# A change to a kernel

A Trainium2 kernel in Tile. Each change is traced through the code before it is run; then its result is given, and at the end why.

## The inputs

The reference program's inputs, by name, type and shape:

~~~text
x: float32 [4, 512, 64, 64]
L0_conv_wq: float32 [128, 512]
L0_conv_bq: float32 [128]
L0_conv_wk: float32 [128, 512]
L0_conv_bk: float32 [128]
L0_conv_wv: float32 [128, 512]
L0_conv_bv: float32 [128]
L0_conv_wo: float32 [512, 128]
L0_conv_bo: float32 [512]
L1_conv_W1: float32 [128, 512]
L1_conv_s1: float32 [128]
L1_conv_b1: float32 [128]
L1_conv_Wr: float32 [32, 128]
L1_conv_sr: float32 [32]
L1_conv_br: float32 [32]
L1_conv_Ws: float32 [392, 32]
L1_conv_bs: float32 [392]
L1_conv_W3: float32 [512, 128]
L1_conv_s3: float32 [512]
L1_conv_b3: float32 [512]
~~~

## The kernel

This version passes the check below.

~~~python
from contextlib import ExitStack
import concourse.bass as bass
import concourse.tile as tile
from concourse import mybir
from concourse._compat import with_exitstack
from concourse.masks import make_identity
F32 = mybir.dt.float32
AF = mybir.ActivationFunctionType
ALU = mybir.AluOpType
AX = mybir.AxisListType
B, C, H, W = 4, 512, 64, 64
N = H * W
P = 128
CT = C // P
CH = 512
NCH = N // CH
RW = CH // W
HF = 256
NHF = N // HF
QU = 1024
K = 7
PAD = 3
NTAP = K * K
GC = 16
G = P // GC
CR = 32
NSLOT = (NTAP + 3) // 4
O_WK, O_WV, O_WQ, O_WO, O_W1, O_W3 = (i * 512 for i in range(6))
O_WP = 6 * 512
O_WT = O_WP + P
O_WR = O_WT + NTAP * G
O_WS = O_WR + P
NWT = O_WS + NSLOT * P
V_BQ, V_BK, V_S1, V_B1, V_SR, V_BR = range(6)
V_BO, V_S3, V_B3 = 6, 10, 14
V_BS = 18
V_BV = V_BS + NTAP
V_BVC = V_BV + P
V_SP, V_BP = V_BVC + 1, V_BVC + 2
NVEC = V_BVC + 3
UR = 4
NT = UR // 2
SR = UR + K - 2
WP = W + 2 * PAD
DXA = 4
TAPS_A_US = 0.70
PE_COLUMN = 0.43 / 256
DVE_OP, POOL_OP = 0.7, 1.28
COPY_US, X_US, PIX_US, LAND_US = (5.9, 4.4), 3.8, 1.5, 3.0
SAFE = (1e-30, 1e20)
@with_exitstack
def fast_path(
    ctx: ExitStack,
    tc: tile.TileContext,
    x: bass.AP,
    wts: bass.AP,
    vecs: bass.AP,
    out: bass.AP,
    verdict,
):
    nc = tc.nc
    def pool(name, bufs, **kw):
        return ctx.enter_context(tc.tile_pool(name=name, bufs=bufs, **kw))
    const = pool("const", 1)
    xpool = pool("x", 6)
    kvpool = pool("kv", 1)
    ptpool = pool("pt", 5)
    sapool = pool("sa", 2)
    sbpool = pool("sb", 1)
    redpool = pool("red", 3)
    work1 = pool("work1", 1)
    work2 = pool("work2", 2)
    prods = pool("prods", 7)
    scratch = pool("scratch", 1, space=bass.MemoryType.DRAM)
    ps = pool("ps", 2, space=bass.MemoryType.PSUM)
    ps1 = pool("ps1", 1, space=bass.MemoryType.PSUM)
    wt = const.tile([P, O_WR], F32, name="wt")
    vec = const.tile([P, NVEC], F32, name="vec")
    ones = const.tile([P, P], F32, name="ones")
    ident = const.tile([P, P], F32, name="ident")
    rls = const.tile([B * NCH, CH], F32, name="rls")
    zero = const.tile([WP, PAD, P], F32, name="zero")
    pix = [
        scratch.tile([H + 2 * PAD, WP, P], F32, tag=f"pix{i}", name=f"pix{i}") for i in range(2)
    ]
    x_r = x.rearrange("b (t p) n -> b p t n", p=P)
    out_r = out.rearrange("b (t p) n -> b p t n", p=P)
    finishing, closing, taps = [], [], []
    pe = 0.0
    due, seen = 0.0, 0.0
    free = {"dve": 0.0, "pool": 0.0, "dma": 0.0}
    tail = []
    reds, sums_c = {}, {}
    pending, loaded = [], {}
    spare = [2, 1]
    def until(us):
        while pe < us and not tail:
            yield "wait"
    def pe_us(us):
        nonlocal pe
        pe += us
    def takes(engine, us):
        free[engine] = max(free[engine], pe) + us
        return free[engine]
    def load_x(kind, b, c):
        xt = xpool.tile([P, CT, CH], F32, tag="x", name=f"{kind}_{b}_{c}")
        takes("dma", X_US)
        nc.sync.dma_start(xt, x_r[b, :, :, c * CH : (c + 1) * CH])
        return xt
    nc.sync.dma_start(wt[:, :O_WQ], wts[:, :O_WQ])
    nc.scalar.dma_start(vec, vecs)
    xa = {(0, c): load_x("xa", 0, c) for c in range(2)}
    xb = {}
    nc.scalar.dma_start(wt[:, O_WQ:], wts[:, O_WQ:O_WR])
    nc.gpsimd.memset(ones, 1.0)
    make_identity(nc, ident)
    nc.gpsimd.memset(zero, 0.0)
    def w_slice(off, t):
        return wt[:, off + t * P : off + (t + 1) * P]
    def v1(i):
        return vec[:, i : i + 1]
    def mm(o, lhsT, rhs, start=True, stop=True, shared=1):
        pe_us(rhs.free_size() * PE_COLUMN / shared)
        nc.tensor.matmul(o, lhsT=lhsT, rhs=rhs, start=start, stop=stop)
    def step(queue, n):
        while n and queue:
            try:
                if next(queue[0]) == "wait":
                    return False
                n -= 1
            except StopIteration:
                queue.pop(0)
        return not n
    def pace():
        nonlocal due, seen
        due, seen = min(due + TAPS_A_US * (pe - seen), 10), pe
        for _ in range(2):
            if due < 1 or not step(taps, 1):
                break
            due -= 1
    def pump():
        for task in list(pending):
            b, u, part, written = task
            if not spare[part]:
                continue
            pending.remove(task)
            spare[part] -= 1
            dx, n = ((0, DXA), (DXA, K - DXA))[part]
            copies = (sapool, sbpool)[part].tile(
                [P, SR, n, P], F32, tag="s", name=f"copies_{b}_{u}_{part}"
            )
            for h in range(2):
                rows = pix[b % 2][UR * u + h : UR * u + h + SR, dx : dx + W, :]
                windows = bass.AP(
                    tensor=rows.tensor, offset=rows.offset, ap=[[P, W], [WP * P, SR], [1, n * P]]
                )
                nc.sync.dma_start(
                    copies[h * W : (h + 1) * W].rearrange("p r x c -> p r (x c)"), windows
                )
            free["dma"] = max(free["dma"], written)
            loaded[b, u, part] = copies, takes("dma", COPY_US[part]) + LAND_US
    def chores():
        step(finishing, 1)
        step(closing, 1)
        pace()
    def involution(b, u):
        i, red = u % 2, reds[b, u // 2]
        yield from until(free["dve"] + 0.5)
        pw = ps1.tile([P, NT, CH], F32, tag="w", name=f"pw_{b}_{u}")
        for t in range(NT):
            rows = slice(t * (P // NT), t * (P // NT) + CR + 1)
            pixels = slice((i * NT + t) * P, (i * NT + t + 1) * P)
            mm(
                pw[:, t, : NTAP * G], red[rows, pixels], wt[rows, O_WT : O_WT + NTAP * G],
                shared=2,
            )
        yield from until(pe + 0.5)
        acc = work2.tile([P, NT, 2, P], F32, tag="acc", name=f"acc_{b}_{u}")
        last_row = K * (K - 1) * G
        first = True
        for part, dxs in enumerate((range(DXA), range(DXA, K))):
            copies, landed = loaded.pop((b, u, part))
            ops = [(dx, dy, 2, (dx * (K - 1) + dy) * G) for dx in dxs for dy in range(0, K - 1, 2)]
            ops += [(dx, K - 1, min(2, dxs.stop - dx), last_row + dx * G) for dx in dxs[::2]]
            for dx, dy, n, col in ops:
                while not tail and (
                    pe < landed or free["dve"] > pe + 3.0 or free["pool"] > pe + 6.0
                ):
                    yield "wait"
                free["pool"] = max(free["pool"], takes("dve", DVE_OP))
                takes("pool", POOL_OP)
                prod = acc
                if not first:
                    prod = prods.tile([P, NT, 2, P], F32, tag="prod", name=f"prod_{b}_{u}_{col}")
                x0 = dx - dxs.start
                if dy < K - 1:
                    image = copies[:, dy : dy + UR, x0, :].rearrange("p (t d) c -> p t d c", t=NT)
                else:
                    image = copies[:, dy : dy + UR - 1 : 2, x0 : x0 + n, :]
                weights = pw[:, :, col : col + n * G].unsqueeze(3)
                nc.vector.tensor_tensor(
                    prod[:, :, :n, :].rearrange("p t d (g c) -> p t d g c", g=G),
                    image.rearrange("p t d (g c) -> p t d g c", g=G),
                    weights.broadcast_to([P, NT, n * G, GC])
                    .rearrange("p t (d g) c -> p t d g c", d=n),
                    ALU.mult,
                )
                if not first:
                    nc.gpsimd.tensor_tensor(
                        acc[:, :, :n, :], acc[:, :, :n, :], prod[:, :, :n, :], ALU.add
                    )
                first = False
                yield
            spare[part] += 1
            pump()
        nc.gpsimd.tensor_tensor(acc[:, :, 0, :], acc[:, :, 0, :], acc[:, :, 1, :], ALU.add)
        closing.append(turn_unit(b, u, acc, takes("pool", POOL_OP / 2)))
    def turn_unit(b, u, acc, done):
        c, i = divmod(u, 2)
        yield from until(done + 2.0)
        if i == 0:
            sums_c[b, c] = work1.tile([P, CH], F32, tag="accT", name=f"accT_{b}_{c}")
        pa = ps.tile([P, NT, P], F32, tag="mm", name=f"pa_{b}_{u}")
        for t in range(NT):
            nc.tensor.transpose(pa[:, t, :], acc[:, t, 0, :], ident)
        pe_us(0.25)
        n = NT * P
        nc.scalar.copy(sums_c[b, c][:, i * n : (i + 1) * n], pa.rearrange("p t c -> p (t c)"))
        yield
        if i:
            closing.append(close_chunk(b, c, sums_c.pop((b, c))))
    def close_chunk(b, c, acc):
        xt = xb[b, c]
        yield
        for t in range(CT):
            py = ps.tile([P, CH], F32, tag="mm", name=f"py_{b}_{c}_{t}")
            mm(py, w_slice(O_W3, t), acc)
            takes("dve", DVE_OP)
            nc.vector.scalar_tensor_tensor(
                xt[:, t, :], py, v1(V_S3 + t), xt[:, t, :], ALU.mult, ALU.add
            )
            for _ in range(2):
                yield
        takes("dma", X_US)
        nc.sync.dma_start(out_r[b, :, :, c * CH : (c + 1) * CH], xt)
        del xb[b, c]
    def keys_values(b):
        kt = kvpool.tile([P, N], F32, tag="k", name=f"k_{b}")
        vT = kvpool.tile([P, N // P, P], F32, tag="v", name=f"v_{b}")
        def turn(c, vs):
            pvt = ps1.tile([P, 4, P], F32, tag="acc", name=f"pvt_{b}_{c}")
            for j in range(4):
                nc.tensor.transpose(pvt[:, j, :], vs[:, j * P : (j + 1) * P], ident)
            pe_us(0.5)
            nc.scalar.copy(vT[:, 4 * c : 4 * c + 4, :], pvt)
        last = None
        for c in range(NCH):
            if c + 1 < NCH and (b, c + 1) not in xa:
                xa[b, c + 1] = load_x("xa", b, c + 1)
            if c == NCH - 3:
                xb[b, 0] = load_x("xb", b, 0)
            if b < 2 and c == 4:
                for rows in (slice(0, PAD), slice(PAD + H, None)):
                    nc.sync.dma_start(pix[b][rows].rearrange("r w c -> w r c"), zero)
                for cols in (slice(0, PAD), slice(PAD + W, None)):
                    nc.sync.dma_start(pix[b][PAD : PAD + H, cols, :], zero[:H])
            xt = xa.pop((b, c))
            pk = ps.tile([P, CH], F32, tag="s", name=f"pk_{b}_{c}")
            for t in range(CT):
                mm(pk, w_slice(O_WK, t), xt[:, t, :], t == 0, t == CT - 1)
                if t % 2:
                    chores()
            nc.scalar.activation(
                kt[:, c * CH : (c + 1) * CH], pk, AF.Identity, bias=v1(V_BK)
            )
            if last is not None:
                turn(c - 1, last)
            pv = ps1.tile([P, CH], F32, tag="po", name=f"pv_{b}_{c}")
            for t in range(CT):
                mm(pv, w_slice(O_WV, t), xt[:, t, :], t == 0, t == CT - 1)
                if t % 2:
                    chores()
            last = work2.tile([P, CH], F32, tag="q", name=f"vs_{b}_{c}")
            nc.scalar.copy(last, pv)
        turn(NCH - 1, last)
        return kt, vT
    def queries(b, c):
        xt = xb[b, c]
        pq = ps.tile([P, CH], F32, tag="mm", name=f"pq_{b}_{c}")
        for t in range(CT):
            mm(pq, w_slice(O_WQ, t), xt[:, t, :], t == 0, t == CT - 1)
        q = work2.tile([P, CH], F32, tag="q", name=f"q_{b}_{c}")
        nc.scalar.activation(q, pq, AF.Identity, bias=v1(V_BQ))
        return q
    def finish_chunk(b, c, po, sums):
        xt = xb[b, c]
        on = work2.tile([P, CH], F32, tag="on", name=f"on_{b}_{c}")
        nc.scalar.copy(on, po)
        for _ in range(3):
            yield
        pl = ps.tile([P, CH], F32, tag="mm", name=f"pl_{b}_{c}")
        mm(pl, ones, sums)
        rl = work1.tile([P, CH], F32, tag="rl", name=f"rl_{b}_{c}")
        for i in range(4):
            yield
            cols = slice(i * P, (i + 1) * P)
            takes("dve", 0.9)
            nc.vector.reciprocal(rl[:, cols], pl[:, cols])
        nc.sync.dma_start(rls[b * NCH + c : b * NCH + c + 1, :], rl[:1, :])
        takes("dve", DVE_OP)
        nc.vector.tensor_tensor(on, on, rl, ALU.mult)
        for _ in range(5):
            yield
        for t in range(CT):
            pw = ps.tile([P, CH], F32, tag="mm", name=f"pwo_{b}_{c}_{t}")
            mm(pw, w_slice(O_WO, t), on)
            takes("dve", DVE_OP)
            nc.vector.scalar_tensor_tensor(
                xt[:, t, :], pw, bo[:, t : t + 1], xt[:, t, :], ALU.add, ALU.add
            )
            yield
            if t != 1:
                yield
        p1 = ps.tile([P, CH], F32, tag="mm", name=f"p1_{b}_{c}")
        for t in range(CT):
            mm(p1, w_slice(O_W1, t), xt[:, t, :], t == 0, t == CT - 1)
            if t == 1:
                yield
        o1 = work1.tile([P, CH], F32, tag="o1", name=f"o1_{b}_{c}")
        nc.scalar.activation(o1, p1, AF.Relu, bias=v1(V_B1), scale=v1(V_S1))
        for t in range(CT):
            nc.scalar.activation(xt[:, t, :], xt[:, t, :], AF.Identity, bias=v1(V_B3 + t))
            if t % 2:
                yield
        pp = ps.tile([P, CH // P, P], F32, tag="mm", name=f"pp_{b}_{c}")
        for t in range(CH // P):
            nc.tensor.transpose(pp[:, t, :], o1[:, t * P : (t + 1) * P], ident)
        pe_us(0.5)
        o1t = work1.tile([P, CH // P, P], F32, tag="o1t", name=f"o1t_{b}_{c}")
        nc.scalar.copy(o1t, pp)
        for h in range(2):
            row = PAD + c * RW + h
            nc.sync.dma_start(
                pix[b % 2][row : row + RW - 1 : 2, PAD : PAD + W, :].rearrange("r w c -> w r c"),
                o1t[h * W : (h + 1) * W],
            )
        written = takes("dma", PIX_US) + LAND_US
        pr = ps.tile([P, CH], F32, tag="mm", name=f"pr_{b}_{c}")
        mm(pr, w_slice(O_WP, 0), o1)
        red = redpool.tile([P, CH], F32, tag="red", name=f"red_{b}_{c}")
        nc.scalar.activation(red, pr, AF.Relu, bias=v1(V_BP), scale=v1(V_SP))
        yield
        reds[b, c] = red
        for u in range(max(2 * c - 1, 0), 2 * c + 1 + (c == NCH - 1)):
            pending.extend((b, u, part, written) for part in range(2))
            taps.append(involution(b, u))
        pump()
    def attention(b, kt, vT):
        nj = N // P
        qs, pts, pos, paccs = {}, {}, {}, {}
        qs[0] = queries(b, 0)
        def score(n):
            c, j = divmod(n, nj)
            pss = ps.tile([P, CH], F32, tag="s", name=f"pss_{b}_{c}_{j}")
            mm(pss, kt[:, j * P : (j + 1) * P], qs[c])
            pt = ptpool.tile([P, CH], F32, tag="pt", name=f"pt_{b}_{c}_{j}")
            nc.scalar.activation(pt, pss, AF.Exp)
            pts[n] = pt
        score(0)
        score(1)
        for n in range(NCH * nj):
            c, j = divmod(n, nj)
            if j == 0:
                pos[c] = ps1.tile([P, CH], F32, tag="po", name=f"po_{b}_{c}")
                paccs[c] = ps1.tile([P, CH], F32, tag="acc", name=f"pacc_{b}_{c}")
            if j == 14 and c + 1 < NCH:
                xb[b, c + 1] = load_x("xb", b, c + 1)
            if j == 8 and c == NCH - 1 and b + 1 < B:
                for i in range(2):
                    xa[b + 1, i] = load_x("xa", b + 1, i)
            if j == nj - 8 and c + 1 < NCH:
                qs[c + 1] = queries(b, c + 1)
            if n + 2 < NCH * nj:
                score(n + 2)
            pt = pts.pop(n)
            mm(pos[c], vT[:, j, :], pt, j == 0, j == nj - 1)
            takes("dve", DVE_OP)
            if j == 0:
                nc.vector.tensor_copy(paccs[c], pt)
            elif j < nj - 1:
                nc.vector.tensor_tensor(paccs[c], paccs[c], pt, ALU.add)
            else:
                sums = work1.tile([P, CH], F32, tag="sums", name=f"sums_{b}_{c}")
                nc.vector.tensor_tensor(sums, paccs.pop(c), pt, ALU.add)
                f = finish_chunk(b, c, pos.pop(c), sums)
                next(f)
                finishing.append(f)
            chores()
    for b in range(B):
        kv = keys_values(b)
        if b == 0:
            pb = ps.tile([P, CT], F32, tag="mm", name="pb")
            for t in range(CT):
                mm(pb[:, t : t + 1], w_slice(O_WO, t), v1(V_BVC))
            bo = const.tile([P, CT], F32, name="bo")
            nc.vector.tensor_tensor(bo, pb, vec[:, V_BO : V_BO + CT], ALU.add)
        attention(b, *kv)
    tail.append(True)
    while finishing or closing or taps:
        step(finishing, 3)
        step(closing, 3)
        step(taps, 2)
    ok = const.tile([B * NCH, CH], F32, name="ok")
    nc.vector.tensor_scalar(ok, rls, SAFE[0], None, ALU.is_ge)
    nc.vector.scalar_tensor_tensor(ok, rls, SAFE[1], ok, ALU.is_le, ALU.mult)
    okr = const.tile([B * NCH, 1], F32, name="okr")
    nc.vector.tensor_reduce(okr, ok, AX.X, ALU.min)
    pn = ps.tile([1, 1], F32, tag="mm", name="pn")
    nc.tensor.matmul(pn, lhsT=okr, rhs=ones[: B * NCH, :1], start=True, stop=True)
    nc.vector.tensor_scalar(verdict, pn, float(B * NCH) - 0.5, None, ALU.is_lt)
@with_exitstack
def general_path(
    ctx: ExitStack,
    tc: tile.TileContext,
    x: bass.AP,
    wts: bass.AP,
    vecs: bass.AP,
    out: bass.AP,
):
    nc = tc.nc
    def pool(name, bufs, **kw):
        return ctx.enter_context(tc.tile_pool(name="g_" + name, bufs=bufs, **kw))
    const = pool("const", 1)
    xpool = pool("x", NCH)
    kvpool = pool("kv", 1)
    spool = pool("scores", 12)
    o1pool = pool("o1", 4)
    work2 = pool("work2", 2)
    work3 = pool("work3", 2)
    stat = pool("stat", 4)
    ps = pool("ps", 2, space=bass.MemoryType.PSUM)
    wt = const.tile([P, NWT], F32, name="g_wt")
    vec = const.tile([P, NVEC], F32, name="g_vec")
    ident = const.tile([P, P], F32, name="g_ident")
    ones = const.tile([P, P], F32, name="g_ones")
    x_r = x.rearrange("b (t p) n -> b p t n", p=P)
    out_r = out.rearrange("b (t p) n -> b p t n", p=P)
    def load_x(b, c):
        xt = xpool.tile([P, CT, CH], F32, tag="x", name=f"g_x_{b}_{c}")
        nc.sync.dma_start(xt, x_r[b, :, :, c * CH : (c + 1) * CH])
        return xt
    nc.sync.dma_start(wt[:, :O_WQ], wts[:, :O_WQ])
    nc.scalar.dma_start(vec, vecs)
    xs = {(0, c): load_x(0, c) for c in range(2)}
    nc.scalar.dma_start(wt[:, O_WQ:], wts[:, O_WQ:])
    xs.update({(0, c): load_x(0, c) for c in range(2, NCH)})
    make_identity(nc, ident)
    nc.gpsimd.memset(ones, 1.0)
    def w_slice(off, t):
        return wt[:, off + t * P : off + (t + 1) * P]
    def v1(i):
        return vec[:, i : i + 1]
    fillers = []
    def fill(n):
        while n and fillers:
            try:
                next(fillers[0])
                n -= 1
            except StopIteration:
                fillers.pop(0)
    def fill_all():
        while fillers:
            fill(1000)
    def involution(b, c, o1):
        xt = xs[b, c]
        pr = ps.tile([P, CH], F32, tag="mm", name=f"g_pr_{b}_{c}")
        nc.tensor.matmul(
            pr, lhsT=wt[:, O_WR : O_WR + P], rhs=o1[:, PAD : PAD + RW, PAD : PAD + W],
            start=True, stop=True,
        )
        red = work2.tile([P, CH], F32, tag="red", name=f"g_red_{b}_{c}")
        nc.scalar.activation(red, pr, AF.Relu, bias=v1(V_BR), scale=v1(V_SR))
        yield
        acc = work2.tile([P, RW, W], F32, tag="acc", name=f"g_acc_{b}_{c}")
        for tap in range(NTAP):
            r0 = CR * (tap % 4)
            dy, dx = divmod(tap, K)
            pw = ps.tile([P, RW, W], F32, tag="w", name=f"g_pw_{b}_{c}_{tap}")
            nc.tensor.matmul(
                pw.rearrange("p r w -> p (r w)"),
                lhsT=w_slice(O_WS, tap // 4)[r0 : r0 + CR, :],
                rhs=red[r0 : r0 + CR, :],
                start=True, stop=True,
            )
            prod = acc
            if tap:
                prod = work3.tile([P, RW, W], F32, tag="prod", name=f"g_prod_{b}_{c}_{tap}")
            nc.vector.scalar_tensor_tensor(
                prod, pw, v1(V_BS + tap), o1[:, dy : dy + RW, dx : dx + W], ALU.add, ALU.mult
            )
            if tap:
                nc.gpsimd.tensor_tensor(acc, acc, prod, ALU.add)
            yield
        for t in range(CT):
            py = ps.tile([P, CH], F32, tag="mm", name=f"g_py_{b}_{c}_{t}")
            nc.tensor.matmul(
                py, lhsT=w_slice(O_W3, t), rhs=acc.rearrange("p r w -> p (r w)"),
                start=True, stop=True,
            )
            nc.vector.scalar_tensor_tensor(
                xt[:, t, :], py, v1(V_S3 + t), xt[:, t, :], ALU.mult, ALU.add
            )
            nc.scalar.activation(xt[:, t, :], xt[:, t, :], AF.Identity, bias=v1(V_B3 + t))
            yield
        nc.sync.dma_start(out_r[b, :, :, c * CH : (c + 1) * CH], xt)
        del xs[b, c]
        if b + 1 < B:
            xs[b + 1, c] = load_x(b + 1, c)
    def keys_values(b):
        kt = kvpool.tile([P, N], F32, tag="k", name=f"g_k_{b}")
        vT = kvpool.tile([P, N // P, P], F32, tag="v", name=f"g_v_{b}")
        for c in range(NCH):
            while (b, c) not in xs:
                fill(1)
            xt = xs[b, c]
            pk = ps.tile([P, CH], F32, tag="s", name=f"g_pk_{b}_{c}")
            for t in range(CT):
                nc.tensor.matmul(
                    pk, lhsT=w_slice(O_WK, t), rhs=xt[:, t, :],
                    start=(t == 0), stop=(t == CT - 1),
                )
            nc.scalar.activation(
                kt[:, c * CH : (c + 1) * CH], pk, AF.Identity, bias=v1(V_BK)
            )
            pv = ps.tile([P, 4, P], F32, tag="pt", name=f"g_pv_{b}_{c}")
            for j in range(4):
                for t in range(CT):
                    nc.tensor.matmul(
                        pv[:, j, :], lhsT=xt[:, t, j * P : (j + 1) * P], rhs=w_slice(O_WV, t),
                        start=(t == 0), stop=(t == CT - 1),
                    )
                fill(5)
            nc.vector.tensor_tensor(
                vT[:, 4 * c : 4 * c + 4, :],
                pv,
                vec[:, V_BV : V_BV + P].unsqueeze(1).broadcast_to([P, 4, P]),
                ALU.add,
            )
        fill_all()
        return kt, vT
    def scores(b, h, kt, res):
        xt = xs[b, h // 2]
        x0 = (h % 2) * HF
        pq = ps.tile([P, HF], F32, tag="mm", name=f"g_pq_{b}_{h}")
        for t in range(CT):
            nc.tensor.matmul(
                pq, lhsT=w_slice(O_WQ, t), rhs=xt[:, t, x0 : x0 + HF],
                start=(t == 0), stop=(t == CT - 1),
            )
        q = work2.tile([P, HF], F32, tag="q", name=f"g_q_{b}_{h}")
        nc.scalar.activation(q, pq, AF.Identity, bias=v1(V_BQ))
        for i in range(2):
            mx = stat.tile([P, 8], F32, tag="mx", name=f"g_mx_{b}_{h}_{i}")
            tiles = []
            for n in range(N // 512):
                if n % 2 == 0:
                    st = spool.tile([P, QU], F32, tag="s", name=f"g_s_{b}_{h}_{i}_{n}")
                    tiles.append(st)
                pss = ps.tile([P, 512], F32, tag="s", name=f"g_pss_{b}_{h}_{i}_{n}")
                nc.tensor.matmul(
                    pss, lhsT=q[:, i * P : (i + 1) * P], rhs=kt[:, n * 512 : (n + 1) * 512],
                    start=True, stop=True,
                )
                nc.vector.tensor_scalar(
                    st[:, (n % 2) * 512 : (n % 2 + 1) * 512], pss, 1.0, None,
                    ALU.mult, ALU.max, accum_out=mx[:, n : n + 1],
                )
                if n < N // 512 - 1:
                    yield
            nmx = stat.tile([P, 1], F32, tag="nmx", name=f"g_nmx_{b}_{h}_{i}")
            nc.vector.tensor_reduce(nmx, mx, AX.X, ALU.max, negate=True)
            ls = stat.tile([P, 4], F32, tag="ls", name=f"g_ls_{b}_{h}_{i}")
            for u, st in enumerate(tiles):
                nc.scalar.activation(st, st, AF.Exp, bias=nmx, accum_out=ls[:, u : u + 1])
            l = stat.tile([P, 1], F32, tag="l", name=f"g_l_{b}_{h}_{i}")
            nc.vector.tensor_reduce(l, ls, AX.X, ALU.add)
            rl = stat.tile([P, 1], F32, tag="rl", name=f"g_rl_{b}_{h}_{i}")
            nc.vector.reciprocal(rl, l)
            diag = work2.tile([P, P], F32, tag="diag", name=f"g_diag_{b}_{h}_{i}")
            nc.vector.tensor_scalar(diag, ident, rl, None, ALU.mult)
            res["rows"].append(tiles)
            res["diag"].append(diag)
            yield
    def attend(b, h, vT, res, nxt):
        xt = xs[b, h // 2]
        x0 = (h % 2) * HF
        po = ps.tile([P, HF], F32, tag="mm", name=f"g_po_{b}_{h}")
        def step_transposes(s):
            ppt = ps.tile([P, 2, HF], F32, tag="pt", name=f"g_ppt_{b}_{h}_{s}")
            for jj in range(2):
                j = 2 * s + jj
                u, o = divmod(j * P, QU)
                for i in range(2):
                    nc.tensor.transpose(
                        ppt[:, jj, i * P : (i + 1) * P], res["rows"][i][u][:, o : o + P], ident
                    )
            pT = work3.tile([P, 2, HF], F32, tag="pT", name=f"g_pT_{b}_{h}_{s}")
            nc.scalar.copy(pT, ppt)
            return pT
        nsteps = N // (2 * P)
        pT = step_transposes(0)
        for s in range(nsteps):
            for _ in range(2 if s < 4 else 1):
                next(nxt, None)
            pT_next = step_transposes(s + 1) if s + 1 < nsteps else None
            for jj in range(2):
                j = 2 * s + jj
                nc.tensor.matmul(
                    po, lhsT=vT[:, j, :], rhs=pT[:, jj, :],
                    start=(j == 0), stop=(j == N // P - 1),
                )
            pT = pT_next
            fill(2)
        prl = ps.tile([P, HF], F32, tag="mm", name=f"g_prl_{b}_{h}")
        for i in range(2):
            nc.tensor.matmul(
                prl[:, i * P : (i + 1) * P], lhsT=ones, rhs=res["diag"][i], start=True, stop=True
            )
        rlb = work2.tile([P, HF], F32, tag="rlb", name=f"g_rlb_{b}_{h}")
        nc.scalar.copy(rlb, prl)
        on = work2.tile([P, HF], F32, tag="on", name=f"g_on_{b}_{h}")
        nc.vector.tensor_tensor(on, po, rlb, ALU.mult)
        for t2 in range(CT // 2):
            pw = ps.tile([P, 2, HF], F32, tag="mm", name=f"g_pwo_{b}_{h}_{t2}")
            for k in range(2):
                nc.tensor.matmul(
                    pw[:, k, :], lhsT=w_slice(O_WO, 2 * t2 + k), rhs=on, start=True, stop=True
                )
            for k in range(2):
                t = 2 * t2 + k
                nc.vector.scalar_tensor_tensor(
                    xt[:, t, x0 : x0 + HF], pw[:, k, :], v1(V_BO + t), xt[:, t, x0 : x0 + HF],
                    ALU.add, ALU.add,
                )
    def new_o1(b, c):
        o1 = o1pool.tile([P, RW + 2 * PAD, W + 2 * PAD], F32, tag="o1", name=f"g_o1_{b}_{c}")
        nc.gpsimd.memset(o1[:, :, :PAD], 0.0)
        nc.gpsimd.memset(o1[:, :, PAD + W :], 0.0)
        if c == 0:
            nc.gpsimd.memset(o1[:, :PAD, PAD : PAD + W], 0.0)
        if c == NCH - 1:
            nc.gpsimd.memset(o1[:, PAD + RW :, PAD : PAD + W], 0.0)
        return o1
    for b in range(B):
        kt, vT = keys_values(b)
        o1s = {0: new_o1(b, 0)}
        cur = {"rows": [], "diag": []}
        for _ in scores(b, 0, kt, cur):
            pass
        for h in range(NHF):
            nxt_res = {"rows": [], "diag": []}
            nxt = scores(b, h + 1, kt, nxt_res) if h + 1 < NHF else iter(())
            attend(b, h, vT, cur, nxt)
            for _ in nxt:
                pass
            cur = nxt_res
            if h % 2 == 0:
                continue
            c = h // 2
            p1 = ps.tile([P, RW, W], F32, tag="mm", name=f"g_p1_{b}_{c}")
            for t in range(CT):
                nc.tensor.matmul(
                    p1.rearrange("p r w -> p (r w)"), lhsT=w_slice(O_W1, t), rhs=xs[b, c][:, t, :],
                    start=(t == 0), stop=(t == CT - 1),
                )
            o1 = o1s[c]
            inner = o1[:, PAD : PAD + RW, PAD : PAD + W]
            nc.scalar.activation(inner, p1, AF.Relu, bias=v1(V_B1), scale=v1(V_S1))
            if c + 1 < NCH:
                o1s[c + 1] = new_o1(b, c + 1)
                nc.gpsimd.tensor_copy(
                    o1s[c + 1][:, :PAD, PAD : PAD + W], o1[:, RW : RW + PAD, PAD : PAD + W]
                )
            if c > 0:
                nc.gpsimd.tensor_copy(
                    o1s[c - 1][:, PAD + RW :, PAD : PAD + W], o1[:, PAD : 2 * PAD, PAD : PAD + W]
                )
                fill_all()
                fillers.append(involution(b, c - 1, o1s.pop(c - 1)))
        fillers.append(involution(b, NCH - 1, o1s.pop(NCH - 1)))
    fill_all()
def attention_then_involution(tc, x, wts, vecs, out):
    nc = tc.nc
    with tc.tile_pool(name="verdict", bufs=1) as vpool:
        verdict = vpool.tile([1, 1], mybir.dt.int32, name="verdict")
        fast_path(tc, x, wts, vecs, out, verdict)
        again = nc.values_load(verdict[0:1, 0:1], min_val=0, max_val=1)
        with tc.If(again > 0):
            general_path(tc, x, wts, vecs, out)
def _channels(v, n):
    return v.reshape(n, P).T
def kernel(**inputs):
    import numpy as np
    import concourse.bacc as bacc
    from concourse.bass_utils import run_bass_kernel_spmd
    a = {k: np.asarray(v) for k, v in inputs.items()}
    l0 = {k[8:]: v for k, v in a.items() if k.startswith("L0_conv_")}
    l1 = {k[8:]: v for k, v in a.items() if k.startswith("L1_conv_")}
    def by_channel_tile(w):
        return w.T.reshape(CT, P, P).transpose(1, 0, 2).reshape(P, CT * P)
    ws = np.repeat(l1["Ws"].reshape(G, NTAP, CR), GC, axis=0)
    ws4 = np.zeros((4, CR, NSLOT, P), ws.dtype)
    for k in range(NTAP):
        ws4[k % 4, :, k // 4, :] = ws[:, k, :].T
    wp = np.zeros((P, P), np.float32)
    wtap = np.zeros((P, NTAP * G), np.float32)
    vp = np.zeros((P, 2), np.float32)
    kg = np.concatenate([l1["Ws"], l1["bs"][:, None]], axis=1).reshape(G, K, K, CR + 1)
    kg = np.concatenate(
        [
            kg[:, : K - 1].transpose(2, 1, 0, 3).reshape(-1, CR + 1),
            kg[:, K - 1].transpose(1, 0, 2).reshape(-1, CR + 1),
        ]
    ).T
    for r0 in (0, P // 2):
        wp[:, r0 : r0 + CR] = l1["Wr"].T
        vp[r0 : r0 + CR, 0], vp[r0 : r0 + CR, 1] = l1["sr"], l1["br"]
        vp[r0 + CR, 1] = 1.0
        wtap[r0 : r0 + CR + 1] = kg
    wts = np.concatenate(
        [
            by_channel_tile(l0["wk"]),
            by_channel_tile(l0["wv"]),
            by_channel_tile(l0["wq"]),
            l0["wo"].T,
            by_channel_tile(l1["W1"]),
            l1["W3"].T,
            wp,
            wtap,
            np.tile(l1["Wr"].T, (1, 4)),
            ws4.reshape(P, NSLOT * P),
        ],
        axis=1,
    )
    vecs = np.concatenate(
        [
            l0["bq"][:, None],
            l0["bk"][:, None],
            l1["s1"][:, None],
            l1["b1"][:, None],
            np.tile(l1["sr"], 4)[:, None],
            np.tile(l1["br"], 4)[:, None],
            _channels(l0["bo"], CT),
            _channels(l1["s3"], CT),
            _channels(l1["b3"], CT),
            np.repeat(l1["bs"].reshape(G, NTAP), GC, axis=0),
            np.broadcast_to(l0["bv"], (P, P)),
            l0["bv"][:, None],
            vp,
        ],
        axis=1,
    )
    arrays = {
        "x_dram": np.ascontiguousarray(a["x"]).reshape(B, C, N),
        "wts_dram": np.ascontiguousarray(wts),
        "vecs_dram": np.ascontiguousarray(vecs),
    }
    nc = bacc.Bacc("TRN2", target_bir_lowering=False, num_devices=1)
    args = [
        nc.dram_tensor(n, v.shape, mybir.dt.from_np(v.dtype), kind="ExternalInput").ap()
        for n, v in arrays.items()
    ]
    args.append(nc.dram_tensor("out_dram", (B, C, N), F32, kind="ExternalOutput").ap())
    with tile.TileContext(nc) as tc:
        attention_then_involution(tc, *args)
    r = run_bass_kernel_spmd(nc, [arrays], core_ids=[0])
    return r.results[0]["out_dram"].reshape(B, C, H, W)
~~~

## The check

Each version is built for the chip and then run in the instruction-level simulator with its race detector on. The run must end, and the outputs must be finite and agree with the reference within bounds. A version can fail by a data race, a semaphore race, a deadlock, NaN or inf, wrong values, a read of memory that it has not written, or a refusal by the build. The simulator fills memory that was never written with NaN and refuses most reads of bytes that still belong to an earlier tile. Tile gives a tile its slot at its first write; tiles of one tag take their slots in the order in which the code first writes them, while other ready work may be reordered; a deadlock over slots is found when the kernel is built.

## Change 1, to the kernel above

~~~diff
--- before.py
+++ after.py
@@ -42,7 +42,7 @@
 NT = UR // 2
 SR = UR + K - 2
 WP = W + 2 * PAD
-DXA = 4
+SHIFTS = (0, 4), (4, 3)
 TAPS_A_US = 0.70
 PE_COLUMN = 0.43 / 256
 DVE_OP, POOL_OP = 0.7, 1.28
@@ -85,12 +85,13 @@
     ]
     x_r = x.rearrange("b (t p) n -> b p t n", p=P)
     out_r = out.rearrange("b (t p) n -> b p t n", p=P)
-    finishing, closing, taps = [], [], []
+    finishing, closing, units = [], [], []
     pe = 0.0
     due, seen = 0.0, 0.0
     free = {"dve": 0.0, "pool": 0.0, "dma": 0.0}
     tail = []
     reds, sums_c = {}, {}
+    made = {}
     pending, loaded = [], {}
     spare = [2, 1]
     def until(us):
@@ -125,7 +126,7 @@
     def step(queue, n):
         while n and queue:
             try:
-                if next(queue[0]) == "wait":
+                if next(queue[0]) in ("wait", "none"):
                     return False
                 n -= 1
             except StopIteration:
@@ -145,7 +146,7 @@
                 continue
             pending.remove(task)
             spare[part] -= 1
-            dx, n = ((0, DXA), (DXA, K - DXA))[part]
+            dx, n = SHIFTS[part]
             copies = (sapool, sbpool)[part].tile(
                 [P, SR, n, P], F32, tag="s", name=f"copies_{b}_{u}_{part}"
             )
@@ -163,58 +164,71 @@
         step(finishing, 1)
         step(closing, 1)
         pace()
-    def involution(b, u):
+    def weights(b, u, part):
         i, red = u % 2, reds[b, u // 2]
-        yield from until(free["dve"] + 0.5)
-        pw = ps1.tile([P, NT, CH], F32, tag="w", name=f"pw_{b}_{u}")
+        n = SHIFTS[part][1] * K * G
+        col = O_WT + part * SHIFTS[0][1] * K * G
+        pw = ps1.tile([P, NT, n], F32, tag=f"w{part}", name=f"pw_{b}_{u}_{part}")
         for t in range(NT):
             rows = slice(t * (P // NT), t * (P // NT) + CR + 1)
             pixels = slice((i * NT + t) * P, (i * NT + t + 1) * P)
-            mm(
-                pw[:, t, : NTAP * G], red[rows, pixels], wt[rows, O_WT : O_WT + NTAP * G],
-                shared=2,
-            )
-        yield from until(pe + 0.5)
-        acc = work2.tile([P, NT, 2, P], F32, tag="acc", name=f"acc_{b}_{u}")
-        last_row = K * (K - 1) * G
-        first = True
-        for part, dxs in enumerate((range(DXA), range(DXA, K))):
-            copies, landed = loaded.pop((b, u, part))
-            ops = [(dx, dy, 2, (dx * (K - 1) + dy) * G) for dx in dxs for dy in range(0, K - 1, 2)]
-            ops += [(dx, K - 1, min(2, dxs.stop - dx), last_row + dx * G) for dx in dxs[::2]]
-            for dx, dy, n, col in ops:
-                while not tail and (
-                    pe < landed or free["dve"] > pe + 3.0 or free["pool"] > pe + 6.0
-                ):
-                    yield "wait"
-                free["pool"] = max(free["pool"], takes("dve", DVE_OP))
-                takes("pool", POOL_OP)
-                prod = acc
-                if not first:
-                    prod = prods.tile([P, NT, 2, P], F32, tag="prod", name=f"prod_{b}_{u}_{col}")
-                x0 = dx - dxs.start
-                if dy < K - 1:
-                    image = copies[:, dy : dy + UR, x0, :].rearrange("p (t d) c -> p t d c", t=NT)
-                else:
-                    image = copies[:, dy : dy + UR - 1 : 2, x0 : x0 + n, :]
-                weights = pw[:, :, col : col + n * G].unsqueeze(3)
-                nc.vector.tensor_tensor(
-                    prod[:, :, :n, :].rearrange("p t d (g c) -> p t d g c", g=G),
-                    image.rearrange("p t d (g c) -> p t d g c", g=G),
-                    weights.broadcast_to([P, NT, n * G, GC])
-                    .rearrange("p t (d g) c -> p t d g c", d=n),
-                    ALU.mult,
-                )
-                if not first:
-                    nc.gpsimd.tensor_tensor(
-                        acc[:, :, :n, :], acc[:, :, :n, :], prod[:, :, :n, :], ALU.add
+            mm(pw[:, t, :], red[rows, pixels], wt[rows, col : col + n], shared=2)
+        made[b, u, part] = pw, pe + 0.5
+    def involution():
+        while True:
+            while not units:
+                yield "none"
+            b, u = units.pop(0)
+            acc = work2.tile([P, NT, 2, P], F32, tag="acc", name=f"acc_{b}_{u}")
+            first = True
+            for part, (dx0, nx) in enumerate(SHIFTS):
+                if (b, u, part) not in made:
+                    weights(b, u, part)
+                pw, begin = made.pop((b, u, part))
+                copies, landed = loaded.pop((b, u, part))
+                ops = [(x, dy, 2, (x * (K - 1) + dy) * G) for x in range(nx) for dy in range(0, K - 1, 2)]
+                ops += [(x, K - 1, min(2, nx - x), (nx * (K - 1) + x) * G) for x in range(0, nx, 2)]
+                for o, (x, dy, n, col) in enumerate(ops):
+                    while not tail and (
+                        pe < max(begin, landed)
+                        or free["dve"] > pe + 3.0
+                        or free["pool"] > pe + 6.0
+                    ):
+                        yield "wait"
+                    free["pool"] = max(free["pool"], takes("dve", DVE_OP * n / 2))
+                    takes("pool", POOL_OP * n / 2)
+                    prod = acc
+                    if not first:
+                        prod = prods.tile(
+                            [P, NT, 2, P], F32, tag="prod", name=f"prod_{b}_{u}_{part}_{o}"
+                        )
+                    if dy < K - 1:
+                        image = copies[:, dy : dy + UR, x, :].rearrange("p (t d) c -> p t d c", t=NT)
+                    else:
+                        image = copies[:, dy : dy + UR - 1 : 2, x : x + n, :]
+                    nc.vector.tensor_tensor(
+                        prod[:, :, :n, :].rearrange("p t d (g c) -> p t d g c", g=G),
+                        image.rearrange("p t d (g c) -> p t d g c", g=G),
+                        pw[:, :, col : col + n * G].unsqueeze(3)
+                        .broadcast_to([P, NT, n * G, GC])
+                        .rearrange("p t (d g) c -> p t d g c", d=n),
+                        ALU.mult,
                     )
-                first = False
-                yield
-            spare[part] += 1
-            pump()
-        nc.gpsimd.tensor_tensor(acc[:, :, 0, :], acc[:, :, 0, :], acc[:, :, 1, :], ALU.add)
-        closing.append(turn_unit(b, u, acc, takes("pool", POOL_OP / 2)))
+                    if not first:
+                        nc.gpsimd.tensor_tensor(
+                            acc[:, :, :n, :], acc[:, :, :n, :], prod[:, :, :n, :], ALU.add
+                        )
+                    first = False
+                    if o == len(ops) // 2:
+                        if part == 0:
+                            weights(b, u, 1)
+                        elif units:
+                            weights(*units[0], 0)
+                    yield
+                spare[part] += 1
+                pump()
+            nc.gpsimd.tensor_tensor(acc[:, :, 0, :], acc[:, :, 0, :], acc[:, :, 1, :], ALU.add)
+            closing.append(turn_unit(b, u, acc, takes("pool", POOL_OP / 2)))
     def turn_unit(b, u, acc, done):
         c, i = divmod(u, 2)
         yield from until(done + 2.0)
@@ -353,7 +367,7 @@
         reds[b, c] = red
         for u in range(max(2 * c - 1, 0), 2 * c + 1 + (c == NCH - 1)):
             pending.extend((b, u, part, written) for part in range(2))
-            taps.append(involution(b, u))
+            units.append((b, u))
         pump()
     def attention(b, kt, vT):
         nj = N // P
@@ -396,6 +410,7 @@
                 next(f)
                 finishing.append(f)
             chores()
+    taps = [involution()]
     for b in range(B):
         kv = keys_values(b)
         if b == 0:
@@ -406,10 +421,10 @@
             nc.vector.tensor_tensor(bo, pb, vec[:, V_BO : V_BO + CT], ALU.add)
         attention(b, *kv)
     tail.append(True)
-    while finishing or closing or taps:
-        step(finishing, 3)
-        step(closing, 3)
-        step(taps, 2)
+    while finishing or closing or units or next(taps[0]) != "none":
+        step(finishing, 1)
+        step(closing, 1)
+        step(taps, 1)
     ok = const.tile([B * NCH, CH], F32, name="ok")
     nc.vector.tensor_scalar(ok, rls, SAFE[0], None, ALU.is_ge)
     nc.vector.scalar_tensor_tensor(ok, rls, SAFE[1], ok, ALU.is_le, ALU.mult)
@@ -716,12 +731,11 @@
     wtap = np.zeros((P, NTAP * G), np.float32)
     vp = np.zeros((P, 2), np.float32)
     kg = np.concatenate([l1["Ws"], l1["bs"][:, None]], axis=1).reshape(G, K, K, CR + 1)
-    kg = np.concatenate(
-        [
-            kg[:, : K - 1].transpose(2, 1, 0, 3).reshape(-1, CR + 1),
-            kg[:, K - 1].transpose(1, 0, 2).reshape(-1, CR + 1),
-        ]
-    ).T
+    cols = []
+    for x0, nx in SHIFTS:
+        part = kg[:, :, x0 : x0 + nx].transpose(2, 1, 0, 3)
+        cols += [part[:, : K - 1].reshape(-1, CR + 1), part[:, K - 1].reshape(-1, CR + 1)]
+    kg = np.concatenate(cols).T
     for r0 in (0, P // 2):
         wp[:, r0 : r0 + CR] = l1["Wr"].T
         vp[r0 : r0 + CR, 0], vp[r0 : r0 + CR, 1] = l1["sr"], l1["br"]
~~~

### Trace

1. Hunks in order.
 - Constants: `DXA` becomes `SHIFTS = (0, 4), (4, 3)`.
 - State: `taps` becomes `units`; `made` is added.
 - `step`: also stops on `"none"`.
 - `pump`: `dx, n = SHIFTS[part]`.
 - `involution`: split into `weights(b, u, part)` and one endless generator. PSUM tag `w` of `[P, NT, CH]` becomes `w0`, `w1` of `[P, NT, n]`. Weight matmuls are issued ahead, halfway through a part.
 - `finish_chunk`: appends `(b, u)` to `units`.
 - Main: `taps = [involution()]`, and a new tail loop with single steps.
 - Host: the columns of `wtap` are reordered per part.

2. Constants and copies. `SHIFTS[0]` gives dx=0, n=4 and `SHIFTS[1]` gives dx=4, n=3, the same as `((0, DXA), (DXA, K - DXA))`. The copies tiles stay `[P, 8, 4, P]` and `[P, 8, 3, P]`, with the same DMA windows. Nothing moves here.

3. Host columns against device columns. `kg` is `[g, dy, dx, r]`. Part 0 transposed is `[dx, dy, g, r]`. Its first six dy flatten to (x·6+dy)·8+g, for 192 columns, and its last row to 192+x·8+g, for 32 columns, 224 in all. The device uses `(x * (K - 1) + dy) * G` and `(nx * (K - 1) + x) * G`, which is 192 at x=0. Part 1 has 144+24=168 columns and starts at `O_WT + 1*4*7*8` = O_WT+224. The total is 392 = `NTAP * G`. Is x=2 in part 1's last row safe? n = min(2, 3-2) = 1 and col = (18+2)·8 = 160, ending at 168. The first op has n=2, so both halves of `acc` are written before any add. The columns agree.

4. PSUM space. `ps` holds `mm` and `s`, two banks each, making 4. `ps1` holds `acc` and `po`, one bank each. `w0` is 2·224·4 = 1792 B and `w1` is 2·168·4 = 1344 B, each padded to one bank. The sum is 8 banks, as before (the old `w` was 4096 B, two banks). It fits.

5. Placement inside those banks. In the old tile `pw[:, t, ...]` had a stride of 512 fp32, so t=0 and t=1 lay in different banks. Now `pw[:, t, :]` of `w0` puts t=0 at bytes 0..895 and t=1 at 896..1791 of the same 2 KiB bank. For `w1` the ranges are 0..671 and 672..1343, again one bank. No single output crosses a bank.

6. Can the second matmul's start flag damage the first? Both use the defaults `start=True, stop=True`. A second `first_mm` clears bits over the bank but keeps data, and neither region is accumulated again. Taken in order, the values would be right.

7. Can the two matmuls run at once? `rows = slice(t * (P // NT), t * (P // NT) + CR + 1)` gives partitions 0..32 for t=0 and 64..96 for t=1. The contractions therefore start on different row groups, 0 and 64, and the operands of t=1 touch none of the strips of t=0. The Trainium skill's TensorE page says that matmuls on distinct row groups run concurrently, with starts about 4 ns apart; they complete in program order, but that does not separate their writes. Here 224 columns stream for much longer than 4 ns. The kernel's own `shared=2` counts on this overlap.

8. Does anything order them? The call `mm(pw[:, t, :], red[rows, pixels], wt[rows, col : col + n], shared=2)` runs for t=0 and then t=1 with no instruction between. Both are TensorE instructions of one tile, so there is only queue order and no semaphore wait. The Trainium skill's PSUM page states that different row tiles may not access one PSUM bank at the same time, that software must synchronise them, and that two such writes into one bank × quadrant raise `PSUM_COLLISION`, or give silently wrong sums at tiny widths. Both outputs cover 128 partitions, hence all four quadrants of the bank. This is a bank conflict between two writes, met at unit (0, 0), part 0, and at every later `weights` call. Disjoint columns do not help, since the rule is by bank.

9. Are other packed banks of the same kind? `pa`, `pp` and `pvt` hold several transposes in one bank, but each reads all 128 partitions, so it is one full-height row tile. `pb` likewise uses `w_slice(O_WO, t)` at full height. Among the packed tiles, only `weights` mixes row groups 0 and 64.

10. Issue-ahead slots. At o = 14//2 = 7 of part 0, `weights(b, u, 1)` writes `w1`. The previous unit's part-1 ops, the last readers of that slot, are already emitted. At o = 11//2 = 5 of part 1, `weights(*units[0], 0)` writes `w0`, whose readers, the 14 ops of part 0, are all emitted. If `units` is empty there, `if (b, u, part) not in made` issues it later. No slot cycle.

11. `loaded.pop` presence. For c=1, `pending` gets (1,0), (1,1), (2,0), (2,1), and `pump()` runs in the same resume that fills `units`. `spare` is [2, 1]. After each part `spare[part] += 1; pump()` loads the next one, so part 1 of unit u+1 is loaded when unit u ends. The key exists at each pop. `reds[b, u // 2]` is set before `units.append`, so the prefetch finds it.

12. `red` and `acc` slots. Each unit still takes 14+11 = 25 ops at the same pace rate, so the backlog on the three `red` slots keeps its size. `acc` has 2 slots, and its earlier reader `turn_unit` is stepped in each chore. In the tail one closing step goes with each tap, against 25 taps per unit and about 9 or 10 steps per chunk of closing. That keeps up.

13. Tail exit. With `finishing`, `closing` and `units` empty, `next(taps[0])` is called in the condition and again by `step(taps, 1)`, two resumes per pass. The resume that follows the last op appends `turn_unit(3, 15)` and then yields `"none"`. If it falls in the condition, the loop ends with `closing` non-empty and chunk 7 of batch 3 is never stored. If it falls in `step`, the next pass sees `closing` and drains it. Which one happens depends on the parity of the remaining ops, which turns on the pacing floats and is not settled here. It stays a possible second fault.

14. Weighing. The collision of step 8 is structural: adjacent, unordered, overlapping matmuls from row tiles 0 and 64 into one bank, starting with the first unit. The tail exit is only possible and comes at the very end. Column order, slots and space close cleanly. The forecast is a race report on the PSUM bank at the first pair of weight matmuls.

Verdict before the run: it fails with a data race (chance of passing: 12 in 100).

### Result

The version failed with a data race.

~~~text
PsumBankConflict: PSUM bank conflict (core 0): PE WRITE(pw_0_0_0_706) and the earlier PE WRITE(pw_0_0_0_706) both use PSUM bank 6, partitions 0-31, and nothing orders them: the earlier instruction is PE instruction #233 and engine PE is only synchronized with PE instructions through #230. PSUM collision: two Tensor Engine matmuls from different row tiles (stationary operands at SBUF partitions 0 and 64, tiling mode 64x128) write the same PSUM bank quadrant (partitions 0-127 and 0-127) without ordering. The PE array runs different row tiles of one tiling mode concurrently; on trn2 this is NRT error 1004 (PSUM_COLLISION) at 4 or more fp32 columns per matmul and silently wrong sums at 1-2 columns.
Prior Instruction I-707 :  PE Matmult wait:S[Activation_49]>=89 out=[dt.float32@pw_0_0_0_706_set:[[448, 128], [1, 224]]] in=[dt.float32@wt_97_set+3200:[[3592, 33], [1, 224]], dt.float32@red_0_0_691_set:[[512, 33], [1, 128]]] start_tensor_calc=True stop_tensor_calc=True tile_size=(64, 128) tile_position=(0, 0) 
Current Instruction I-708 :  PE Matmult out=[dt.float32@pw_0_0_0_706_set+224:[[448, 128], [1, 224]]] in=[dt.float32@wt_97_set+233088:[[3592, 33], [1, 224]], dt.float32@red_0_0_691_set+32896:[[512, 33], [1, 128]]] start_tensor_calc=True stop_tensor_calc=True tile_size=(64, 128) tile_position=(64, 0) 
~~~

## Trying a fix

Steps 7 and 8 found it: I-707 and I-708, row tiles 0 and 64, both write bank 6 of pw_0_0_0_706. Eight banks leave none to split off, so both pixel tiles must share one row tile. Step 13's tail exit needs a second look at closing.

~~~diff
--- before.py
+++ after.py
@@ -171,7 +171,7 @@
         pw = ps1.tile([P, NT, n], F32, tag=f"w{part}", name=f"pw_{b}_{u}_{part}")
         for t in range(NT):
-            rows = slice(t * (P // NT), t * (P // NT) + CR + 1)
+            rows = slice(0, CR + 1)
             pixels = slice((i * NT + t) * P, (i * NT + t + 1) * P)
-            mm(pw[:, t, :], red[rows, pixels], wt[rows, col : col + n], shared=2)
+            mm(pw[:, t, :], red[rows, pixels], wt[rows, col : col + n])
         made[b, u, part] = pw, pe + 0.5
     def involution():
@@ -422,5 +422,5 @@
         attention(b, *kv)
     tail.append(True)
-    while finishing or closing or units or next(taps[0]) != "none":
+    while finishing or closing or units or next(taps[0]) != "none" or closing:
         step(finishing, 1)
         step(closing, 1)
~~~

Both matmuls now use partitions 0 to 32, so queue order suffices; the host fills both copies alike. Space stays at eight banks. The pacing count grows without shared=2, which shifts emission slightly. In the tail, unit 15 likely takes resumes 1 to 3 in step, then even ones in the condition, so resume 26 would exit early; the added test drains closing. Slot order under the shifted pacing is the remaining risk. Chance of passing: 88 in 100.

The patched version passed the check.

The run confirms that one row tile for both matmuls clears the conflict; the patched version was not run on a chip. The patch cures the fault. It gives up the overlap of the pair, and partitions 64 to 96 of `red` and of the tap columns of `wt` now go unread. "must share one row tile" is too strong: one `[P, NT, CH]` tile in two banks would also keep the row tiles apart, at the price of the separate slots `w0` and `w1`. The added `or closing` was not tested alone, so it is not proven.

## Why change 1 failed

The deciding rule stands in the message and in the PSUM page of the Trainium skill: different row tiles of one tiling mode may not write one bank × quadrant at the same time, and software must order them. Before the change, `[P, NT, CH]` strode t by 512 fp32, exactly one bank, so each row tile had its own. A chip would be harmed as well: the page reports error 1004 at four or more fp32 columns (not run).

The trace in hindsight. The forecast was right. Step 8 decided it, resting on steps 5 and 7. Step 12 miscounts with "about 9 or 10 steps per chunk of closing": `close_chunk` yields 1 + 8 = 9 times and its two `turn_unit` generators once each, so 11. Its conclusion survives, since a chunk brings 50 tap steps. Step 2 gives the copies tiles 8 rows, but `SR = UR + K - 2` is 9, so they are `[P, 9, 4, P]` and `[P, 9, 3, P]`; its conclusion that nothing moves there holds.

Step 13 leaves the parity to the pacing floats, but once `tail` is set the waits fall away and a unit takes 25 resumes and one more to close. The code settles the parity. Unit 15 takes its first resume in `step`, and `turn_unit` of unit 14 keeps `closing` filled for the next two passes, so resumes 2 and 3 fall in `step` as well. From then on the even resumes fall in the condition, and resume 26 ends the loop early; no run showed it. The patched version looks at `closing` again after the resume in the condition, so it does not have that fault.

To carry over. When a PSUM tile that receives matmuls from different row tiles of one tiling mode is shrunk or split, check that the stride between their outputs still puts each row tile in a bank of its own; otherwise, where they write one bank × quadrant, the matmuls must be ordered by a wait or an explicit drain, or share one row tile. Disjoint columns and queue order on TensorE do not protect them.
